# A change to a kernel

A Trainium2 kernel in raw Bass. Each change is traced through the code before it is run; then its result is given, and at the end why.

## The inputs

From the reference program:

~~~python
kernel_name = 'mk_adaln_attn_ffn_d1_seqx_r4_30e63d'
~~~

The reference program's inputs, by name, type and shape:

~~~text
x: float32 [64, 64, 256]
cond_8: float32 [64, 8]
L0_cond_W_base: float32 [256, 256]
L0_cond_b_base: float32 [256]
L0_cond_As: float32 [8, 16, 256]
L0_cond_Bs: float32 [8, 256, 16]
L0_attn_q_w: float32 [256, 256]
L0_attn_k_w: float32 [256, 256]
L0_attn_v_w: float32 [256, 256]
L0_attn_o_w: float32 [256, 256]
L0_attn_cs_w1: float32 [64, 256]
L0_attn_cs_b1: float32 [64]
L0_attn_cs_w2: float32 [16, 64]
L0_attn_cs_b2: float32 [16]
L0_attn_decay_params: float32 [16, 16]
L0_cond2_weight: float32 [8, 256, 256]
L0_cond2_mask: float32 [256, 256]
L0_cond2_bias: float32 [256]
L0_ffn_ln1_g: float32 [256]
L0_ffn_ln1_b: float32 [256]
L0_ffn_ln2_g: float32 [256]
L0_ffn_ln2_b: float32 [256]
L0_ffn_Wq: float32 [256, 256]
L0_ffn_Wk: float32 [256, 256]
L0_ffn_Wv: float32 [256, 256]
L0_ffn_Wo: float32 [256, 256]
L0_ffn_Wg: float32 [256, 8]
L0_ffn_W1: float32 [8, 256, 1024]
L0_ffn_b1: float32 [8, 1024]
L0_ffn_W2: float32 [8, 1024, 256]
L0_ffn_b2: float32 [8, 256]
~~~

## The kernel

This version passes the check below. Parts that the changes do not touch are left out, as marked.

~~~python
import concourse.bass as bass
from concourse import mybir
from contextlib import ExitStack
F32 = mybir.dt.float32
F16 = mybir.dt.float16
BF16 = mybir.dt.bfloat16
U32 = mybir.dt.uint32
I32 = mybir.dt.int32
ALU = mybir.AluOpType
ACT = mybir.ActivationFunctionType
AX_X = mybir.AxisListType.X
P = 128
B, T, D = 64, 64, 256
H, DH = 16, 16
E, R = 8, 16
F = 1024
CH = D // P
FC = F // P
GB = 4
GT = GB * T
NG = B // GB
NT = GT // P
# ... lines 23 to 34 stand in the diff
WE = 2 * D * F // P
W2_AT = WE // 2
W_SCALE = 256.0
DC = 64
# ... lines 39 to 43 left out
def bass_adaln_attn_ffn(nc, x_t, cond_t, w_base, b_base, lora_a, lora_b, wq, wk, wv, wo, cs_w1, cs_b1, cs_w2,
                        cs_b2, decay, c2_w, c2_mask, c2_bias, ln1_g, ln1_b, ln2_g, ln2_b, fq, fk, fv, fo, fg,
                        fw, fb1, fb2, ident_in, pad_ids, out):
    with ExitStack() as ctx:
        def sb(name, shape, dt=F32):
            return ctx.enter_context(nc.sbuf_tensor(name, shape, dt))
# ... lines 50 to 56 stand in the diff
        def carve(shape, dt=F32):
            n = 1
            for k in shape[1:]:
                n *= k
            words = n * (2 if dt in (F16, BF16) else 4) // 4
            a = arena[:, taken[0]:taken[0] + words]
            taken[0] += words
            assert taken[0] <= E * WE
            if dt != F32:
                a = a.bitcast(dt)
            names = "abcdefg"[:len(shape) - 1]
            if len(names) > 1:
                a = a.rearrange(f"p ({' '.join(names)}) -> p {' '.join(names)}", **dict(zip(names[1:], shape[2:])))
            return a
        xs = nc.dram_tensor("rows_by_expert", [NROWS, ROW // 2], I32, kind="Internal").ap()
        w_split = nc.dram_tensor("w_split", [P, E * 2, 2, W2_AT], F16, kind="Internal").ap()
        w_base_s = carve([P, CH, D])
# ... lines 74 to 84 stand in the diff
        cond_all = sb("cond_all", [P, E, B])
        b_base_s = sb("b_base_s", [P, CH])
        cs_b1_s = sb("cs_b1_s", [DC, 1])
        cs_b2_s = sb("cs_b2_s", [P, CH])
# ... lines 89 to 104 left out
        xt = carve([P, CH, GT])
        lora_h = carve([P, GT])
        y0t = carve([P, CH, GT])
        cs_h = carve([P, GT])
        lc = carve([P, CH * GT])
        lam = carve([P, CH * GT])
        lam_first = carve([P, CH * GT])
        cum = carve([P, CH * GT])
        cum_mid = carve([P, CH * GB])
        cum_inv = carve([P, CH * GT])
        v_decay = carve([P, GB, NR * CH, PW])
        k_decay = carve([P, CH, GB, 2, T])
# ... lines 117 to 124 stand in the diff
        q_block = carve([P, CH, GB, NR, T])
        q_pair = carve([P, CH, GB, 2, T], BF16)
# ... lines 127 to 135 stand in the diff
        mv = sb("mv", [P, NT, 2])
        var_e = sb("var_e", [P, NT])
        rstd = sb("rstd", [P, NT])
        row_max = sb("row_max", [P, GB, CH * NR])
# ... lines 140 to 143 left out
        top_i = sb("top_i", [P, NT, 8], U32)
        top_f = sb("top_f", [P, NT, 8])
        ex = sb("ex", [P, NT, E])
        ex_sum = sb("ex_sum", [P, NT])
        two_sum = sb("two_sum", [P, NT])
        pick = sb("pick", [P, NT, 2, E])
# ... lines 150 to 156 stand in the diff
        ones = sb("ones", [P, P])
        picked = sb("picked", [P, NT, E])
        rank = sb("rank", [P, NT, E])
        tot = sb("tot", [P, NT, E])
        before = sb("before", [P, NT + 1, E])
        region0 = sb("region0", [P, E])
        slot = sb("slot", [P, K, NT, E])
        pos_f = sb("pos_f", [P, K, NT])
# ... lines 165 to 179 stand in the diff
        past_n = sb("past_n", [P, NJT, E])
        tile_e = sb("tile_e", [P, NJT])
        tile_first = sb("tile_first", [P, NJT])
        tile_row = sb("tile_row", [P, NJT])
        tile_e_i = sb("tile_e_i", [P, NJT], I32)
        tile_row_i = sb("tile_row_i", [P, NJT], I32)
        ones8 = sb("ones8", [P, E])
        b1_all = sb("b1_all", [P, E, FC])
        b2_f = probs[0:1, :, :, :, :].rearrange("p b c r t -> p (b c r t)")[:, 0:E * D].rearrange("p (e d) -> p e d", e=E)
# ... lines 189 to 199 stand in the diff
                 "xg_made xg_used x1_ready x1_kept z_ready z_kept var_made rstd_made hn_made ht_ready ht_kept "
                 "qb_ready qb_kept kb_ready kb_kept vb_ready vb_kept smax_ready max_kept shift_made st_ready p_kept "
                 "pv_ready ctx_kept ctxt_ready ctxt_kept wo_ready z2_kept acc_made mt_ready mt_kept gate_ready lg_made "
                 "logits_kept ex_made stage_in split_made split_out m_made rows_made ranks_ready ranks_kept pos_made scattered acc_out "
                 "pads_out tables_made zero_rows t_ready xt_kept h_ready h_kept hid_split hi_made "
                 "ye_ready ye_kept added ").split()
        names += [f"srows_in{k}" for k in range(UNROLL)] + [f"w_in{e}" for e in range(E)]
        s = {n: sem(n) for n in names}
        CONSTS = 21
        DECAY_STEPS = 8
# ... lines 210 to 216 stand in the diff
            (w_base_s, w_base), (lora_a_s, lora_a), (lora_b_s, lora_b), (wq_s, wq), (wk_s, wk), (wv_s, wv),
            (wo_s, wo), (fq_s, fq), (fk_s, fk), (fv_s, fv), (fo_s, fo), (cs_w1_s, cs_w1), (cs_w2_s, cs_w2),
            (fg_s, fg), (c2_w_s, c2_w), (c2_mask_s, c2_mask), (cs_b1_s, cs_b1), (cs_b2_s, cs_b2),
            (decay_s, decay), (b_base_s, b_base), (ident, ident_in), (b1_all, fb1), (b2_f, fb2)]
        @block.sync
        def _(sp):
            for n in names:
                if n not in software:
                    sp.sem_inc(s[n], START)
            for dst, src in loads:
                sp.dma_start(dst[:], src).then_inc(s["weights_in"], 16)
            for j, src in enumerate((ln1_g, ln1_b)):
                sp.dma_start(lng[:, j, :], src).then_inc(s["weights_in"], 16)
            sp.dma_start(c2_bias_s[:], c2_bias.partition_broadcast(P)).then_inc(s["weights_in"], 16)
            sp.dma_start(cond_all[:], cond_t.partition_broadcast(P)).then_inc(s["weights_in"], 16)
            for e in range(E):
                sp.dma_start(cond_er[e * R:(e + 1) * R, :], cond_t[e, :].partition_broadcast(R)).then_inc(s["weights_in"], 16)
            for j in range(2):
                sp.dma_start(ln2_rows[:, j, :], (ln2_g, ln2_b)[j].partition_broadcast(P)).then_inc(s["weights_in"], 16)
            sp.wait_ge(s["consts_made"], START + CONSTS)
            sp.dma_start(out[NTOK:NTOK + P, :], zeros[:, :]).then_inc(s["zero_rows"], 16)
            sp.dma_start(pad_row[:, ID_AT:ID_AT + 2].bitcast(I32), pad_ids).then_inc(s["zero_rows"], 16)
            sp.dma_start(xt[:, :, :], x_t[:, :, 0:GT]).then_inc(s["xt_in"], 16)
            def weights_in(i):
                sp.wait_ge(s["split_made"], START + i)
                sp.dma_start(stage[:, :], fw[:, bass.ds(i, 1), :].rearrange("p e w -> p (e w)")).then_inc(s["stage_in"], 16)
            def halves_out(i):
                sp.wait_ge(s["split_made"], START + i + 1)
                sp.dma_start(w_split[:, bass.ds(i, 1), :, :].rearrange("p e s w -> p (e s) w"),
                             halves[:, :, :]).then_inc(s["split_out"], 16)
            def x_in(i):
                sp.wait_ge(s["x1t_kept"], START + i)
                sp.dma_start(xt[:, :, :], x_t[:, :, bass.ds(i * GT, GT)]).then_inc(s["xt_in"], 16)
            weights_in(0)
            x_in(1)
            with sp.Fori(2, NG) as i:
# ... lines 253 to 288 stand in the diff
            nc.gpsimd.memset(par_mask[:], 1.0).then_inc(s["consts_made"], 1)
            nc.gpsimd.memset(causal[:], 1.0).then_inc(s["consts_made"], 1)
            nc.gpsimd.memset(same_head[:], 1.0).then_inc(s["consts_made"], 1)
# ... lines 292 to 295 left out
            nc.gpsimd.memset(pad_row[:], 0.0).then_inc(s["consts_made"], 1)
            nc.gpsimd.memset(ones_h[:], 1.0).then_inc(s["consts_made"], 1)
# ... lines 298 to 306 left out
            pool.wait_ge(s["consts_made"], START + 18)
            nc.gpsimd.affine_select(out=lower[:, :], in_=lower[:, :], compare_op=ALU.is_gt, fill=0.0,
                                    base=0, pattern=[[1, P]], channel_multiplier=-1).then_inc(s["consts_made"], 1)
            pool.wait_ge(s["consts_made"], START + 19)
            for half in range(2):
                rows_ = slice(half * T, half * T + T)
                nc.gpsimd.affine_select(out=causal[rows_, :], in_=causal[rows_, :], compare_op=ALU.is_ge, fill=0.0,
                                        base=0, pattern=[[1, T]], channel_multiplier=-1).then_inc(s["consts_made"], 1)
                pool.wait_ge(s["consts_made"], START + 20 + half)
            pool.wait_ge(s["consts_made"], START + CONSTS)
            pool.wait_ge(s["mask_done"], START + 6)
            G = nc.gpsimd
            def then(ins, name, i, k):
                ins.then_inc(s[name], 1)
                pool.wait_ge(s[name], i * 2 + (START + k))
            def tick(n):
                pool.wait_ge(s["ticks"], START + n)
                G.tensor_tensor(pool_tick[:, 0:1], pool_tick[:, 1:2], pool_tick[:, 1:2], ALU.mult).then_inc(s["ticks"], 1)
            def first_norm(i):
                pool.wait_ge(s["var_made"], START + i * 2 + 1)
                G.tensor_tensor(rstd[:], var_e[:], expo[:], ALU.pow).then_inc(s["rstd_made"], 1)
            def scale_weights(i):
                pool.wait_ge(s["stage_in"], START + i * 16 + 16)
                then(G.tensor_tensor(stage[:, :], stage[:, :], scale_w[:, 0:1].to_broadcast([P, W2_AT]), ALU.mult), "split_steps", i, 1)
            def split_weights(i):
                pool.wait_ge(s["split_out"], START + i * 16)
                then(G.tensor_tensor(halves[:, 0, :], stage[:, :], scale_w[:, 1:2].to_broadcast([P, W2_AT]), ALU.add), "split_steps", i, 2)
                G.tensor_tensor(halves[:, 1, :], stage[:, :], halves[:, 0, :], ALU.subtract).then_inc(s["split_made"], 1)
            def shifts(i):
                for b in range(GB):
                    pool.wait_ge(s["max_kept"], START + i * GB + b + 1)
                    if b >= 2:
                        pool.wait_ge(s["st_ready"], START + i * GB + b - 1)
                    G.tensor_tensor(shift[:, b % 2, :, :], row_max[:, b, :].unsqueeze(2).to_broadcast([P, CH * NR, T]),
                                    diag_ones[:, :].unsqueeze(1).to_broadcast([P, CH * NR, T]), ALU.mult).then_inc(s["shift_made"], 1)
            def second_norm(i):
                pool.wait_ge(s["var_made"], START + i * 2 + 2)
                G.tensor_tensor(rstd[:], var_e[:], expo[:], ALU.pow).then_inc(s["rstd_made"], 1)
                pool.wait_ge(s["hn_made"], START + i * (2 * NT) + 2 * NT)
                then(G.tensor_tensor(m_tm[:, :, :], hn[:, :, :], ln2_rows[:, 0, :].unsqueeze(1).to_broadcast([P, NT, D]), ALU.mult), "row_steps", i, 1)
                G.tensor_tensor(m_tm[:, :, :], m_tm[:, :, :], ln2_rows[:, 1, :].unsqueeze(1).to_broadcast([P, NT, D]), ALU.add).then_inc(s["m_made"], 1)
            def expert_rows(i):
                pool.wait_ge(s["m_made"], START + i + 1)
                pool.wait_ge(s["scattered"], 16 + i * (K * NT * 16))
                then(G.tensor_tensor(rows[:, :, 0:D], m_tm[:, :, :], scale_w[:, 1:2].unsqueeze(2).to_broadcast([P, NT, D]), ALU.add), "row_steps", i, 2)
                G.tensor_tensor(rows[:, :, D:2 * D], m_tm[:, :, :], rows[:, :, 0:D], ALU.subtract).then_inc(s["rows_made"], 1)
            def scatter(i):
                pool.wait_ge(s["rows_made"], START + i + 1)
                pool.wait_ge(s["pos_made"], START + i + 1)
                tick(i)
                for t in range(NT):
                    for k in range(K):
                        G.indirect_dma_start(out=xs[:, :], out_offset=bass.IndirectOffsetOnAxis(ap=pos_u[:, k, t:t + 1], axis=0),
                                             in_=rows[:, t, :].bitcast(I32), in_offset=None).then_inc(s["scattered"], 16)
# ... lines 361 to 371 left out
            pool.wait_ge(s["zero_rows"], START + 32)
            pool.wait_ge(s["mask_done"], START + 6)
            G.indirect_dma_start(out=xs[:, :], out_offset=bass.IndirectOffsetOnAxis(ap=alone_pos[:, :], axis=0),
                                 in_=pad_row[:, :].bitcast(I32), in_offset=None).then_inc(s["scattered"], 16)
            G.indirect_dma_start(out=out[:, :], out_offset=bass.IndirectOffsetOnAxis(ap=pad_row[:, ID_AT:ID_AT + 2].bitcast(U32), axis=0),
                                 in_=zeros[:, :], in_offset=None, compute_op=ALU.add).then_inc(s["added"], 16)
            groups(0, finish=False, send=False)
            groups(1, send=False)
            with pool.Fori(2, NG) as h:
                groups(h)
            second_norm(NG - 1)
# ... lines 383 to 400 stand in the diff
                return nc.tensor.matmul(o, l, r, start=first, stop=last, skip_group_check=True)
            def wait(name, v):
                pe.wait_ge(s[name], START + v)
# ... lines 404 to 407 left out
            def project(o, w, x):
                for n in range(CH):
                    for c in range(CH):
                        last = mm(o[:, n * GT:(n + 1) * GT], w[:, c, n * P:(n + 1) * P], x[:, c, :], c == 0, c == CH - 1)
                return last
            def project_tokens(o, w, x):
                for t in range(NT):
                    for c in range(CH):
                        last = mm(o[:, t * D:(t + 1) * D], x[:, c, t * P:(t + 1) * P], w[:, c, :], c == 0, c == CH - 1)
                return last
            def to_features(o, x):
                for c in range(CH):
                    for t in range(NT):
                        last = nc.tensor.transpose(o[:, c * GT + t * P:c * GT + (t + 1) * P], x[:, t, c * P:(c + 1) * P], ident[:, :])
                return last
            def lora(i):
                wait("xt_in", i * 16 + 16)
                wait("s_kept", i * GB)
                for c in range(CH):
                    last = mm(bank[0][:, 0:GT], lora_a_s[:, c, :], xt[:, c, :], c == 0, c == CH - 1)
# ... lines 428 to 438 left out
            def decay_first(i):
                wait("y0_kept", i + 1)
                wait("x1t_kept", i)
# ... lines 442 to 477 left out
            def x1_to_tokens(i):
                wait("x1t_kept", i + 1)
# ... lines 480 to 483 left out
                last.then_inc(s["x1_ready"], 1)
            def mixed(i, g):
# ... lines 486 to 492 left out
                last.then_inc(s["z_ready"] if g == E - 1 else s["xg_used"], 1)
            def first_norm(i):
                wait("x1_kept", i + 1)
                wait("hn_made", i * (2 * NT) + NT)
                to_features(bank[5], hn).then_inc(s["ht_ready"], 1)
            def softmax_operands(i):
                wait("ht_kept", i + 1)
                wait("logits_kept", i)
                project(bank[6], fq_s, ht).then_inc(s["qb_ready"], 1)
                wait("ctxt_kept", i)
                project(bank[7], fk_s, ht).then_inc(s["kb_ready"], 1)
                wait("z_kept", i + 1)
                project_tokens(bank[4], fv_s, ht).then_inc(s["vb_ready"], 1)
# ... lines 506 to 539 left out
            def context_to_features(i):
                wait("p_kept", i * GB + GB)
                wait("ctx_kept", i * NT + NT)
                to_features(bank[7], ctxn).then_inc(s["ctxt_ready"], 1)
            def context_projection(i):
                wait("ctxt_kept", i + 1)
                project_tokens(bank[4], fo_s, ctx_t).then_inc(s["wo_ready"], 1)
# ... lines 547 to 549 left out
            def gating(i):
# ... lines 551 to 554 left out
                last.then_inc(s["gate_ready"], 1)
            def ranks(i):
                wait("lg_made", i + 1)
                pk = picked[:, :, :].rearrange("p t e -> p (t e)")
                mm(bank[3][:, 0:NT * E], lower[:, :], pk, True, True)
                mm(bank[3][:, NT * E:2 * NT * E], ones[:, :], pk, True, True).then_inc(s["ranks_ready"], 1)
# ... lines 561 to 625 left out
            wait("ranks_kept", NG)
            wait("mt_kept", NG)
            wait("tables_made", 3)
# ... lines 629 to 680 stand in the diff
                act.wait_ge(s[name], START + v)
            A = nc.scalar.activation
            wait("weights_in", W_IN)
            A(base_t[:, :], decay_s[:, :], ACT.Tanh, scale=0.5).then_inc(s["derived"], 1)
# ... lines 685 to 692 left out
            def keep_y0(i):
                wait("y0_ready", i + 1)
                wait("q_ready", i)
                for o in range(CH):
                    last = A(y0t[:, o, :], bank[1][:, o * GT:(o + 1) * GT], ACT.Identity, bias=b_base_s[:, o:o + 1])
                last.then_inc(s["y0_kept"], 1)
            def keep_decay_first(i):
                wait("cs1_ready", i + 1)
                A(cs_h[0:DC, :], bank[2][0:DC, 0:GT], ACT.Tanh, bias=cs_b1_s[:, :]).then_inc(s["cs1_kept"], 1)
            def keep_decay_second(i):
                wait("cs2_ready", i + 1)
                wait("k_kept", i)
                for c in range(CH):
                    last = A(lc[:, c * GT:(c + 1) * GT], bank[0][:, c * GT:(c + 1) * GT], ACT.Tanh, scale=0.5, bias=half_b2[:, c:c + 1])
# ... lines 707 to 711 left out
            def keep_y(i):
                wait("y_ready", i + 1)
                wait("o_ready", i)
                nc.scalar.copy(yt[:, :, :], bank[1][:, :].rearrange("p (c t) -> p c t", c=CH)).then_inc(s["y_kept"], 1)
            def keep_x1(i):
                wait("acc_out", i * 16)
                wait("x1_ready", i + 1)
                nc.scalar.copy(acc[:, :, :], bank[5][:, :].rearrange("p (t d) -> p t d", t=NT)).then_inc(s["x1_kept"], 1)
            def keep_norm(i):
                wait("ht_ready", i + 1)
                wait("gate_ready", i)
                for c in range(CH):
                    last = A(ht[:, c, :], bank[5][:, c * GT:(c + 1) * GT], ACT.Identity, scale=lng[:, 0, c:c + 1], bias=lng[:, 1, c:c + 1])
                last.then_inc(s["ht_kept"], 1)
# ... lines 726 to 735 left out
            def keep_softmax_values(i):
                wait("vb_ready", i + 1)
                wait("pv_ready", i * NT)
                keep_values(bank[4], v_pair).then_inc(s["vb_kept"], 1)
            def exponentials(i, b):
                wait("st_ready", i * GB + b + 1)
                A(probs[:, b, :, :, :].rearrange("p c r t -> p (c r t)"), bank[7 if b % 2 == 0 else 4][:, :], ACT.Exp,
                  scale=float(DH) ** -0.5).then_inc(s["p_kept"], 1)
# ... lines 744 to 749 left out
            def router(i):
                wait("lg_made", i + 1)
                A(ex[:, :, :], lg[:, :, :], ACT.Exp).then_inc(s["ex_made"], 1)
            def put_out(i):
                wait("acc_made", i + 1)
                act.dma_start(out[bass.ds(i * GT, GT), :].rearrange("(n p) d -> p n d", p=P), acc[:, :, :]).then_inc(s["acc_out"], 16)
            def groups(i, finish=True, begin=True):
# ... lines 757 to 769 left out
                if begin:
                    keep_y(i)
# ... lines 772 to 780 left out
            keep_y(0)
# ... lines 782 to 787 left out
            put_out(NG - 1)
            wait("tables_made", 3)
            wait("split_made", NG)
# ... lines 791 to 804 stand in the diff
                hidden(i, False)
        @block.vector
        def _(dve):
            V = nc.vector
            steps = {"setup_steps": 0, "decay_steps": 0, "ffn_steps": 0, "route_steps": 0, "table_steps": 0}
            def wait(name, v):
                dve.wait_ge(s[name], (16 if name in software else START) + v)
            def then(ins, name, base=0):
                steps[name] += 1
                ins.then_inc(s[name], 1)
                dve.wait_ge(s[name], base + (START + steps[name]))
            def step(ins):
                then(ins, "setup_steps")
            def tick():
                V.tensor_copy(tick_s[:, 0:1], tick_s[:, 1:2])
# ... lines 820 to 822 left out
            V.memset(region0[:, :], 0.0)
# ... lines 824 to 826 left out
            V.memset(scale_w[:, 0:1], W_SCALE)
            V.memset(scale_w[:, 1:2], 0.0)
            V.tensor_copy(pid[:, :], pid_u[:, :])
            V.tensor_copy(id_h[:, :], ident[:, :])
# ... lines 831 to 837 stand in the diff
            step(V.tensor_scalar(b2_f[:, :, :], b2_f[:, :, :], W_SCALE, None, ALU.mult))
            step(V.tensor_copy(b2_s[:, 0, :, :], b2_f[:, :, :]))
            step(V.tensor_tensor(b2_s[:, 1, :, :], b2_f[:, :, :], b2_s[:, 0, :, :], ALU.subtract))
            for half in range(2):
                rows_ = slice(half * T, half * T + T)
                V.memset(same_head[rows_, 1 - half, :], 0.0)
                V.memset(v_pair[rows_, :, :, PV + half:PV + half + 1], 1.0)
                V.tensor_copy(diag_ones[rows_, :], ident[rows_, rows_]).then_inc(s["mask_done"], 1)
            V.tensor_reduce(par_mask[:, 0:1], ident[:, :].rearrange("p (q a f) -> p q a f", a=2, f=DH)[:, :, 0, :], mybir.AxisListType.XY, ALU.add).then_inc(s["mask_done"], 1)
            V.tensor_reduce(par_mask[:, 1:2], ident[:, :].rearrange("p (q a f) -> p q a f", a=2, f=DH)[:, :, 1, :], mybir.AxisListType.XY, ALU.add).then_inc(s["mask_done"], 1)
            V.tensor_scalar(half_b2[:], cs_b2_s[:], 0.5, None, ALU.mult).then_inc(s["mask_done"], 1)
            step(V.tensor_tensor(c2_w_s[:, :, :, :], c2_w_s[:, :, :, :],
                                 c2_mask_s[:, :, :].unsqueeze(2).to_broadcast([P, CH, E, D]), ALU.mult))
            wait("derived", 1)
            step(V.tensor_scalar(base_t[:, :], base_t[:, :], 0.5, 0.5, ALU.mult, ALU.add))
            V.tensor_scalar(base_11[:, :], base_t[:, :], 1.1, None, ALU.mult)
            V.tensor_scalar(base_01[:, :], base_t[:, :], 0.1, None, ALU.mult).then_inc(s["mask_done"], 1)
            wait("mask_done", 6)
            def keep_lora(i):
                wait("lora_ready", i + 1)
                wait("y0_ready", i)
                V.scalar_tensor_tensor(out=lora_h[:, :].rearrange("p (b t) -> p b t", t=T), in0=bank[0][:, 0:GT].rearrange("p (b t) -> p b t", t=T),
                                       scalar=LORA_SCALE, in1=cond_er[:, bass.ds(i * GB, GB)].unsqueeze(2).to_broadcast([P, GB, T]),
                                       op0=ALU.mult, op1=ALU.mult).then_inc(s["lora_kept"], 1)
            def decays(i):
# ... lines 863 to 876 left out
                first = cum[:, :].rearrange("p (n t) -> p n t", t=T)[:, :, 0:HALF]
# ... lines 878 to 896 left out
            def keep_scores(i, b):
                wait("s_ready", i * GB + b + 1)
                wait("y_ready", i)
                V.tensor_tensor(s_decay[:, b, :, :, :].rearrange("p c r t -> p (c r) t"),
                                bank[3 * (b % 2)][:, :].rearrange("p (n t) -> p n t", t=T),
                                causal[:, :].unsqueeze(1).to_broadcast([P, CH * NR, T]), ALU.mult).then_inc(s["s_kept"], 1)
            def keep_x1t(i):
                wait("o_ready", i + 1)
                wait("xg_made", i * E)
                wait("x1_ready", i)
                V.tensor_tensor(x1t[:, :, :], bank[2][:, :].rearrange("p (c t) -> p c t", c=CH), xt[:, :, :], ALU.add).then_inc(s["x1t_kept"], 1)
            def mix_operand(i, g):
                if g == 0:
                    wait("x1t_kept", i + 1)
                if g >= 2:
                    wait("xg_used", i * (E - 1) + g - 1)
                else:
                    wait("z_ready", i)
                V.tensor_tensor(xg[:, g % 2, :, :].rearrange("p c (b t) -> p c b t", t=T),
                                x1t[:, :, :].rearrange("p c (b t) -> p c b t", t=T),
                                cond_all[:, g, bass.ds(i * GB, GB)].unsqueeze(1).unsqueeze(3).to_broadcast([P, CH, GB, T]), ALU.mult).then_inc(s["xg_made"], 1)
            def ffn_step(ins, i):
                then(ins, "ffn_steps", i * FFN_STEPS)
            def norm(i, k):
# ... lines 921 to 927 left out
                V.tensor_scalar(var_e[:, :], mv[:, :, 1], EPS, None, ALU.add).then_inc(s["var_made"], 1)
            def normalise(i, k):
                wait("rstd_made", i * 2 + k + 1)
                wait("ht_ready", i + k)
                for t in range(NT):
                    V.tensor_scalar(hn[:, t, :], z[:, t, :], mv[:, t, 0:1], rstd[:, t:t + 1], ALU.subtract, ALU.mult).then_inc(s["hn_made"], 1)
            def keep_z(i):
                steps["ffn_steps"] = 0
                wait("z_ready", i + 1)
                V.tensor_tensor(z[:, :, :], bank[4][:, :].rearrange("p (t d) -> p t d", t=NT),
                                c2_bias_s[:, :].unsqueeze(1).to_broadcast([P, NT, D]), ALU.add).then_inc(s["z_kept"], 1)
# ... lines 939 to 958 left out
            def keep_weighted(i, t):
# ... lines 960 to 963 left out
                V.tensor_tensor(ctxn[:, t, :].rearrange("p (h a f) -> p h a f", a=2, f=DH),
                                pv[:, :, 0:PV].rearrange("p h (a f) -> p h a f", a=2),
                                sum_inv[:, t, :, :].unsqueeze(3).to_broadcast([P, CH * NR, 2, DH]), ALU.mult).then_inc(s["ctx_kept"], 1)
            def keep_z2(i):
                wait("wo_ready", i + 1)
                V.tensor_tensor(z[:, :, :], bank[4][:, :].rearrange("p (t d) -> p t d", t=NT), z[:, :, :], ALU.add).then_inc(s["z2_kept"], 1)
                wait("z2_kept", i + 1)
                norm(i, 1)
            def finish_z2(i):
                normalise(i, 1)
                wait("x1_kept", i + 1)
                V.tensor_tensor(acc[:, :, :], acc[:, :, :], z[:, :, :], ALU.add).then_inc(s["acc_made"], 1)
            def keep_logits(i):
                wait("gate_ready", i + 1)
                V.tensor_copy(lg[:, :, :], bank[6][:, 0:NT * E].rearrange("p (t e) -> p t e", e=E)).then_inc(s["logits_kept"], 1)
            def route(i):
# ... lines 980 to 997 left out
                V.tensor_tensor(picked[:, :, :], pick[:, :, 0, :], pick[:, :, 1, :], ALU.add).then_inc(s["lg_made"], 1)
                wait("lg_made", i + 1)
            def rank_rows(i):
# ... lines 1001 to 1009 left out
                wait("scattered", i * (K * NT * 16))
# ... lines 1011 to 1086 left out
            finish_z2(NG - 1)
            keep_logits(NG - 1)
            route(NG - 1)
            rank_rows(NG - 1)
# ... lines 1091 to 1101 stand in the diff
            link(V.tensor_tensor(past[:, :, :], tiles_to[:, :].unsqueeze(1).to_broadcast(bc_e),
                                 tile_j[:, :].unsqueeze(2).to_broadcast(bc_e), ALU.is_le))
            link(V.tensor_tensor(past_n[:, :, :], past[:, :, :], n_tiles[:, :].unsqueeze(1).to_broadcast(bc_e), ALU.mult))
# ... lines 1105 to 1111 stand in the diff
            link(V.tensor_scalar(tile_e[:, :], tile_e[:, :], float(E - 1), None, ALU.min))
# ... lines 1113 to 1151 stand in the diff
            keep_y(NI - 1, UNROLL - 1, expert(NI - 1, UNROLL - 1), False)
def kernel(x, cond_8, L0_cond_W_base, L0_cond_b_base, L0_cond_As, L0_cond_Bs, L0_attn_q_w, L0_attn_k_w, L0_attn_v_w,
           L0_attn_o_w, L0_attn_cs_w1, L0_attn_cs_b1, L0_attn_cs_w2, L0_attn_cs_b2, L0_attn_decay_params,
# ... lines 1155 to 1164 left out
    arrays = {
# ... lines 1166 to 1174 left out
        "cs_w2": np.repeat(t(L0_attn_cs_w2), DH, axis=1),
# ... lines 1176 to 1193 left out
    order = ("x_t cond_t w_base b_base lora_a lora_b wq wk wv wo cs_w1 cs_b1 cs_w2 cs_b2 decay c2_w c2_mask c2_bias "
             "ln1_g ln1_b ln2_g ln2_b fq fk fv fo fg fw fb1 fb2 ident_in pad_ids").split()
# ... lines 1196 to 1200 left out
~~~

## The check

Each version is built for the chip and then run in the instruction-level simulator with its race detector on. The run must end, and the outputs must be finite and agree with the reference within bounds. A version can fail by a data race, a semaphore race, a deadlock, NaN or inf, wrong values, a read of memory that it has not written, or a refusal by the build. The simulator fills memory that was never written with NaN and refuses most reads of bytes that still belong to an earlier tile. The race detector takes semaphore waits and drains, with what follows from them, as order. Queue order serves between TensorE's matmuls and transposes, except in the row-tile case below; on another engine it does not order a compute instruction's write after an earlier compute instruction's read, whatever the distance. It also counts as data races, when nothing orders them, two engines on one PSUM bank and 32-partition quadrant, reads included; two matmuls from different row tiles of one tiling mode into one bank and quadrant; and two Pool instructions in which different Q7 cores both read or both write the same 16 partitions, the cores being counted from each operand's start partition. A wait on an engine's compute instruction covers its earlier compute instructions. Most reads of SBUF or PSUM bytes last written under another tensor's name are refused, padding included.

## Change 1, to the kernel above

~~~diff
--- before.py
+++ after.py
@@ -23,12 +23,16 @@
 NR = 4
 NTOK = B * T
 K = 2
-REGION = NTOK + P
-NROWS = E * REGION + P
-NJ = NTOK * K // P + E
+ST = 2
+TB = ST * P
+REGION = NTOK + TB
+NROWS = E * REGION + TB
+NJ = NTOK * K // TB + E
 UNROLL = 4
 NI = NJ // UNROLL
 NJT = NJ + UNROLL
+NK = NTOK // TB + 1
+HC = 4
 G_AT = 2 * D
 ID_AT = G_AT + 2 * E
 ROW = ID_AT + 2
@@ -50,7 +54,7 @@
         def sem(name):
             return ctx.enter_context(nc.semaphore(name))
         bank = [ctx.enter_context(nc.psum_tensor(f"bank{i}", [P, 512], F32)) for i in range(8)]
-        tbank = [b[:, 0:2 * CH * P // 2].bitcast(F16) for b in bank[6:8]]
+        tbank = [b[:, :].bitcast(F16).rearrange("p (q t) -> p q t", t=TB) for b in bank[6:8]]
         w_all = sb("w_all", [P, E, 2, 2, W2_AT], F16)
         arena = w_all[:, :, :, :, :].rearrange("p e k s w -> p (e k s w)").bitcast(F32)
         taken = [0]
@@ -74,11 +78,9 @@
         lora_a_s = carve([P, CH, P])
         lora_b_s = carve([P, D])
         wq_s, wk_s, wv_s, wo_s = [carve([P, CH, D]) for n in ("wq_s", "wk_s", "wv_s", "wo_s")]
-        fq_s, fk_s, fv_s, fo_s = [carve([P, CH, D]) for n in ("fq_s", "fk_s", "fv_s", "fo_s")]
         cs_w1_s = sb("cs_w1_s", [P, CH, DC])
         cs_w2_s = sb("cs_w2_s", [DC, D])
         fg_s = sb("fg_s", [P, CH, E])
-        c2_w_s = carve([P, CH, E, D])
         c2_mask_s = sb("c2_mask_s", [P, CH, D])
         c2_bias_s = sb("c2_bias_s", [P, D])
         cond_er = sb("cond_er", [P, B])
@@ -117,8 +119,10 @@
         q_decay = carve([P, CH, GB, NR, T])
         s_decay = carve([P, GB, CH, NR, T])
         yt = carve([P, CH, GT])
+        c2_w_s = carve([P, CH, E, D])
+        xg = carve([P, 2, CH, GT])
         x1t = carve([P, CH, GT])
-        xg = carve([P, 2, CH, GT])
+        fq_s, fk_s, fv_s, fo_s = [carve([P, CH, D]) for n in ("fq_s", "fk_s", "fv_s", "fo_s")]
         ht = carve([P, CH, GT])
         v_pair = carve([P, GB, NR * CH, PW])
         k_pair = carve([P, CH, GB, 2, T])
@@ -127,9 +131,9 @@
         k_block = carve([P, CH, GB, NR, T], BF16)
         probs = carve([P, GB, CH, NR, T])
         ctx_t = carve([P, CH, GT])
-        hn = sb("hn", [P, NT, D])
-        z = sb("z", [P, NT, D])
-        ctxn = sb("ctxn", [P, NT, D])
+        hn = carve([P, NT, D])
+        z = carve([P, NT, D])
+        ctxn = carve([P, NT, D])
         tick_s = sb("tick_s", [P, 2])
         pool_tick = sb("pool_tick", [P, 2])
         stats = sb("stats", [P, NT, 6])
@@ -150,7 +154,8 @@
         m_tm = sb("m_tm", [P, NT, D])
         acc = sb("acc", [P, NT, D])
         stage = sb("stage", [P, W2_AT])
-        halves = sb("halves", [P, 2, W2_AT], F16)
+        hid_s = sb("hid_s", [P, 2, 2, FC, TB], F16)
+        halves = hid_s[:, 0, :, :, :].rearrange("p s f t -> p s (f t)")
         rows = sb("rows", [P, NT, ROW], F16)
         ln2_rows = sb("ln2_rows", [P, 2, D])
         lower = sb("lower", [P, P])
@@ -165,15 +170,15 @@
         pos_u = sb("pos_u", [P, K, NT], U32)
         tok_g = sb("tok_g", [P, NT])
         pad_row = sb("pad_row", [P, ROW], F16)
-        pad_pos = sb("pad_pos", [P, E], U32)
+        pad_at = sb("pad_at", [P, E], I32)
         alone_pos = sb("alone_pos", [P, 1], U32)
-        pad_pos_f = sb("pad_pos_f", [P, E])
+        pad_at_f = sb("pad_at_f", [P, E])
         pid_u = sb("pid_u", [P, 1], I32)
         pid = sb("pid", [P, 1])
-        tile_k = sb("tile_k", [P, NTOK // P + 1])
+        tile_k = sb("tile_k", [P, NK])
         tile_ku = sb("tile_ku", [P, NJT], I32)
         tile_j = sb("tile_j", [P, NJT])
-        cmp_k = sb("cmp_k", [P, E, NTOK // P + 1])
+        cmp_k = sb("cmp_k", [P, E, NK])
         n_tiles = sb("n_tiles", [P, E])
         tiles_to = sb("tiles_to", [P, E])
         past = sb("past", [P, NJT, E])
@@ -189,11 +194,10 @@
         b2_s = sb("b2_s", [1, 2, E, D], F16)
         ones_h = sb("ones_h", [1, P], F16)
         id_h = sb("id_h", [P, P], F16)
-        srows = sb("srows", [P, UNROLL, ROW], F16)
-        sxt = sb("sxt", [P, 2, 2 * CH, P], F16)
-        hid = stage[:, :].rearrange("p (k f t) -> p k f t", k=2, f=FC)
-        hid_s = halves[:, :, :].rearrange("p s w -> p (s w)").rearrange("p (k s f t) -> p k s f t", k=2, s=2, f=FC)
-        ys = sb("ys", [P, 2, D])
+        srows = sb("srows", [P, UNROLL, ST, ROW], F16)
+        sxt = sb("sxt", [P, 2, 2 * CH, TB], F16)
+        hid = stage[:, :].rearrange("p (f t) -> p f t", f=FC)
+        ys = sb("ys", [P, ST, D])
         names = ("weights_in xt_in consts_made mask_done derived setup_steps decay_steps ffn_steps route_steps table_steps row_steps split_steps ticks "
                  "lora_ready lora_kept y0_ready y0_kept cs1_ready cs1_kept cs2_ready lc_kept v_ready v_kept "
                  "k_ready k_kept q_ready q_kept s_ready s_kept y_ready y_kept o_ready x1t_kept "
@@ -210,7 +214,7 @@
         FFN_STEPS = 6
         ROUTE_STEPS = 18
         START = 1
-        software = ("scattered", "added", "pads_out")
+        software = ("scattered", "added")
         HALF = T // 2
         block = ctx.enter_context(nc.Block())
         loads = [
@@ -253,36 +257,54 @@
                 x_in(i)
                 halves_out(i - 2)
                 weights_in(i - 1)
+            def expert_in(e):
+                sp.dma_start(w_all[:, e, :, :, :], w_split[:, 2 * e:2 * e + 2, :, :]).then_inc(s[f"w_in{e}"], 16)
             halves_out(NG - 2)
             weights_in(NG - 1)
+            sp.wait_ge(s["split_out"], START + (NG - 1) * 16)
+            sp.wait_ge(s["x1t_kept"], START + NG)
+            sp.wait_ge(s["stage_in"], START + NG * 16)
+            for e in range(3):
+                expert_in(e)
+            sp.wait_ge(s["z_ready"], START + NG)
+            expert_in(3)
+            sp.wait_ge(s["x1_ready"], START + NG)
+            sp.wait_ge(s["ht_kept"], START + NG)
+            sp.wait_ge(s["vb_ready"], START + NG)
+            expert_in(4)
             halves_out(NG - 1)
             sp.wait_ge(s["split_out"], START + NG * 16)
-            sp.wait_ge(s["acc_out"], START + NG * 16)
+            sp.wait_ge(s["acc_made"], START + NG)
+            sp.wait_ge(s["gate_ready"], START + NG)
+            for e in range(5, E):
+                expert_in(e)
+            sp.wait_ge(s["zero_rows"], START + 32)
             sp.wait_ge(s["scattered"], 16 + NG * K * NT * 16)
-            sp.wait_ge(s["lg_made"], START + NG)
-            sp.wait_ge(s["gate_ready"], START + NG)
-            sp.wait_ge(s["rows_made"], START + NG)
-            sp.wait_ge(s["zero_rows"], START + 32)
-            sp.wait_ge(s["xt_in"], START + NG * 16)
+            sp.wait_ge(s["tables_made"], START + 1)
+            pads = pad_row[:, :].bitcast(I32)
             for e in range(E):
-                sp.dma_start(w_all[:, e, :, :, :], w_split[:, 2 * e:2 * e + 2, :, :]).then_inc(s[f"w_in{e}"], 16)
-                if e == 0:
-                    sp.wait_ge(s["pads_out"], E * 16)
-                    sp.wait_ge(s["tables_made"], START + 2)
+                at = sp.value_load(pad_at[0:1, e:e + 1], min_val=0, max_val=E * REGION)
+                for n in range(ST):
+                    sp.dma_start(xs[bass.ds(at + n * P, P), :], pads).then_inc(s["pads_out"], 16)
+            sp.dma_start(xs[E * REGION + P:NROWS, :], pads).then_inc(s["pads_out"], 16)
+            sp.wait_ge(s["pads_out"], START + (E * ST + 1) * 16)
+            sp.wait_ge(s["tables_made"], START + 3)
             def load(i, k):
                 j = i * UNROLL + k
                 row = sp.value_load(tile_row_i[0:1, bass.ds(j, 1)], min_val=0, max_val=E * REGION)
-                sp.dma_start(srows[:, k, :].bitcast(I32), xs[bass.ds(row, P), :]).then_inc(s[f"srows_in{k}"], 16)
+                sp.dma_start(srows[:, k, :, :].bitcast(I32),
+                             xs[bass.ds(row, TB), :].rearrange("(n p) w -> p n w", p=P)).then_inc(s[f"srows_in{k}"], 16)
             for k in range(UNROLL):
                 load(0, k)
             with sp.Fori(1, NI) as i:
                 for k in range(UNROLL):
-                    sp.wait_ge(s["added"], 16 + (i * UNROLL + (k - UNROLL + 1)) * 16)
+                    sp.wait_ge(s["added"], 16 + (i * UNROLL + (k - UNROLL + 1)) * (ST * 16))
                     load(i, k)
-            sp.wait_ge(s["added"], 16 + (NJ - UNROLL + 1) * 16)
+            sp.wait_ge(s["added"], 16 + (NJ - UNROLL + 1) * (ST * 16))
             load(NI, 0)
-            sp.wait_ge(s["added"], 16 + NJ * 16)
+            sp.wait_ge(s["added"], 16 + NJ * ST * 16)
             sp.wait_ge(s["srows_in0"], START + (NI + 1) * 16)
+            sp.wait_ge(s["acc_out"], START + NG * 16)
         W_IN = 16 * (len(loads) + 2 + 2 + E + 2)
         @block.gpsimd
         def _(pool):
@@ -383,18 +405,16 @@
             scatter(NG - 2)
             expert_rows(NG - 1)
             scatter(NG - 1)
-            pool.wait_ge(s["tables_made"], START + 1)
-            for e in range(E):
-                G.indirect_dma_start(out=xs[:, :], out_offset=bass.IndirectOffsetOnAxis(ap=pad_pos[:, e:e + 1], axis=0),
-                                     in_=pad_row[:, :].bitcast(I32), in_offset=None).then_inc(s["pads_out"], 16)
             with pool.Fori(0, NI) as i:
                 for k in range(UNROLL):
-                    j = i * UNROLL + k
-                    pool.wait_ge(s["added"], 16 + j * 16)
-                    pool.wait_ge(s["ye_kept"], START + j + 1)
-                    tick(NG + j)
-                    G.indirect_dma_start(out=out[:, :], out_offset=bass.IndirectOffsetOnAxis(ap=srows[:, k, ID_AT:ID_AT + 2].bitcast(U32), axis=0),
-                                         in_=ys[:, k % 2, :], in_offset=None, compute_op=ALU.add).then_inc(s["added"], 16)
+                    for st in range(ST):
+                        j = i * (UNROLL * ST) + (k * ST + st)
+                        pool.wait_ge(s["added"], 16 + j * 16)
+                        pool.wait_ge(s["ye_kept"], START + j + 1)
+                        tick(NG + j)
+                        G.indirect_dma_start(out=out[:, :],
+                                             out_offset=bass.IndirectOffsetOnAxis(ap=srows[:, k, st, ID_AT:ID_AT + 2].bitcast(U32), axis=0),
+                                             in_=ys[:, st, :], in_offset=None, compute_op=ALU.add).then_inc(s["added"], 16)
         @block.tensor
         def _(pe):
             def mm(o, l, r, first, last):
@@ -629,52 +649,54 @@
             def transposes(i, k):
                 wait(f"srows_in{k % UNROLL}", (i + k // UNROLL) * 16 + 16)
                 for q in range(2 * CH):
-                    last = nc.tensor.transpose(tbank[k % 2][:, q * P:(q + 1) * P], srows[:, k % UNROLL, q * P:(q + 1) * P], id_h[:, :])
+                    for st in range(ST):
+                        last = nc.tensor.transpose(tbank[k % 2][:, q, st * P:(st + 1) * P],
+                                                   srows[:, k % UNROLL, st, q * P:(q + 1) * P], id_h[:, :])
                 last.then_inc(s["t_ready"], 1)
             def up(i, k, e, first):
                 j = i * UNROLL + k
                 x = sxt[:, k % 2, :, :]
                 wait("xt_kept", j + 1)
-                for hf in range(2):
-                    if not (first and k < 2):
-                        wait("h_kept", i * (2 * UNROLL) + (2 * k + hf - 3))
-                    for f in range(4):
-                        o = bank[2 * (k % 2) + hf][:, f * P:(f + 1) * P]
-                        at = (hf * 4 + f) * P
-                        n = 0
+                for n in range(HC):
+                    if not (first and k == 0):
+                        wait("h_kept", j * HC + (n + 1 - HC))
+                    for f in range(2 * n, 2 * n + 2):
+                        o = bank[n][:, (f % 2) * TB:(f % 2 + 1) * TB]
                         for c in range(CH):
                             for ws, xsi in ((0, 0), (0, 1), (1, 0)):
-                                w = w_all[:, bass.ds(e, 1), 0, ws, c * F + at:c * F + at + P].rearrange("p o w -> p (o w)")
-                                last = mm(o, w, x[:, xsi * CH + c, :], n == 0, n == 5)
-                                n += 1
+                                w = w_all[:, bass.ds(e, 1), 0, ws, c * F + f * P:c * F + (f + 1) * P].rearrange("p o w -> p (o w)")
+                                last = mm(o, w, x[:, xsi * CH + c, :], c == 0 and ws == 0 and xsi == 0, c == CH - 1 and ws == 1)
                     last.then_inc(s["h_ready"], 1)
-            def down(i, k, e):
+            def down(i, k, e, first):
                 j = i * UNROLL + k
-                wait("hid_split", j * 2 + 2)
-                o = bank[4 + k % 2][:, 0:D]
-                for sp_ in range(2):
-                    mm(o, ones_h[:, :], b2_s[:, sp_, bass.ds(e, 1), :].rearrange("p o w -> p (o w)"), sp_ == 0, False)
-                for f in range(FC):
-                    for ws, hs in ((0, 0), (0, 1), (1, 0)):
-                        w = w_all[:, bass.ds(e, 1), 1, ws, f * D:(f + 1) * D].rearrange("p o w -> p (o w)")
-                        last = mm(o, hid_s[:, k % 2, hs, f, :], w, False, f == FC - 1)
-                last.then_inc(s["ye_ready"], 1)
+                if not first:
+                    wait("ye_kept", j * ST)
+                wait("hid_split", j * HC + HC)
+                for st in range(ST):
+                    o = bank[4 + st][:, 0:D]
+                    for half in range(2):
+                        mm(o, ones_h[:, :], b2_s[:, half, bass.ds(e, 1), :].rearrange("p o w -> p (o w)"), half == 0, False)
+                    for f in range(FC):
+                        for ws, hs in ((0, 0), (0, 1), (1, 0)):
+                            w = w_all[:, bass.ds(e, 1), 1, ws, f * D:(f + 1) * D].rearrange("p o w -> p (o w)")
+                            last = mm(o, hid_s[:, k % 2, hs, f, st * P:(st + 1) * P], w, False, f == FC - 1 and ws == 1)
+                    last.then_inc(s["ye_ready"], 1)
             def expert(i, k):
-                j = i * UNROLL + k
-                return pe.value_load(tile_e_i[0:1, bass.ds(j, 1)], min_val=0, max_val=E - 1)
+                return pe.value_load(tile_e_i[0:1, bass.ds(i * UNROLL + k, 1)], min_val=0, max_val=E - 1)
             def body(i, first):
+                e = {k: expert(i, k) for k in range(0 if first else -1, UNROLL)}
                 for k in range(UNROLL):
-                    up(i, k, expert(i, k), first)
+                    up(i, k, e[k], first)
                     transposes(i, k + 1)
                     if not (first and k == 0):
-                        down(i, k - 1, expert(i, k - 1))
+                        down(i, k - 1, e[k - 1], first and k == 1)
             for e in range(E):
                 wait(f"w_in{e}", 16)
             transposes(0, 0)
             body(0, True)
             with pe.Fori(1, NI) as i:
                 body(i, False)
-            down(NI - 1, UNROLL - 1, expert(NI - 1, UNROLL - 1))
+            down(NI - 1, UNROLL - 1, expert(NI - 1, UNROLL - 1), False)
         @block.scalar
         def _(act):
             def wait(name, v):
@@ -791,14 +813,15 @@
             wait("split_out", NG * 16)
             def hidden(i, first):
                 for k in range(UNROLL):
-                    e = act.value_load(tile_e_i[0:1, bass.ds(i * UNROLL + k, 1)], min_val=0, max_val=E - 1)
-                    for hf in range(2):
-                        wait("h_ready", i * (2 * UNROLL) + 2 * k + hf + 1)
-                        if not (first and k < 2):
-                            wait("hid_split", i * (2 * UNROLL) + (2 * k + hf - 3))
-                        for f in range(4):
-                            last = A(hid[:, k % 2, hf * 4 + f, :], bank[2 * (k % 2) + hf][:, f * P:(f + 1) * P], ACT.Gelu_apprx_tanh,
-                                     scale=1.0 / W_SCALE, bias=b1_all[:, bass.ds(e, 1), hf * 4 + f])
+                    j = i * UNROLL + k
+                    e = act.value_load(tile_e_i[0:1, bass.ds(j, 1)], min_val=0, max_val=E - 1)
+                    for n in range(HC):
+                        wait("h_ready", j * HC + (n + 1))
+                        if not (first and k == 0):
+                            wait("hid_split", j * HC + (n + 1 - HC))
+                        for f in range(2 * n, 2 * n + 2):
+                            last = A(hid[:, f, :], bank[n][:, (f % 2) * TB:(f % 2 + 1) * TB], ACT.Gelu_apprx_tanh,
+                                     scale=1.0 / W_SCALE, bias=b1_all[:, bass.ds(e, 1), f])
                         last.then_inc(s["h_kept"], 1)
             hidden(0, True)
             with act.Fori(1, NI) as i:
@@ -831,7 +854,7 @@
             V.tensor_copy(tile_j[:, :], tile_ku[:, :])
             step(V.tensor_copy(iota8[:, :], iota8u[:, :]))
             V.tensor_scalar(alone_pos[:, :], pid[:, :], float(E * REGION), None, ALU.add)
-            V.tensor_scalar(tile_k[:, :], tile_j[:, 0:NTOK // P + 1], float(P), None, ALU.mult)
+            V.tensor_scalar(tile_k[:, :], tile_j[:, 0:NK], float(TB), None, ALU.mult)
             step(V.tensor_scalar(region0[:, :], iota8[:, :], float(REGION), None, ALU.mult))
             step(V.tensor_scalar(tok_g[:, :], tile_j[:, 0:NT], float(P), None, ALU.mult))
             step(V.tensor_scalar(tok_g[:, :], tok_g[:, :], pid[:, 0:1], None, ALU.add))
@@ -1091,11 +1114,10 @@
             def link(ins):
                 then(ins, "table_steps")
             count = before[:, 0, :]
-            link(V.tensor_tensor(pad_pos_f[:, :], count, region0[:, :], ALU.add))
-            link(V.tensor_scalar(pad_pos_f[:, :], pad_pos_f[:, :], pid[:, 0:1], None, ALU.add))
-            V.tensor_copy(pad_pos[:, :], pad_pos_f[:, :]).then_inc(s["tables_made"], 1)
-            link(V.tensor_tensor(cmp_k[:, :, :], count.unsqueeze(2).to_broadcast([P, E, NTOK // P + 1]),
-                                 tile_k[:, :].unsqueeze(1).to_broadcast([P, E, NTOK // P + 1]), ALU.is_gt))
+            link(V.tensor_tensor(pad_at_f[:, :], count, region0[:, :], ALU.add))
+            V.tensor_copy(pad_at[:, :], pad_at_f[:, :]).then_inc(s["tables_made"], 1)
+            link(V.tensor_tensor(cmp_k[:, :, :], count.unsqueeze(2).to_broadcast([P, E, NK]),
+                                 tile_k[:, :].unsqueeze(1).to_broadcast([P, E, NK]), ALU.is_gt))
             link(V.tensor_reduce(n_tiles[:, :], cmp_k[:, :, :], AX_X, ALU.add))
             link(V.tensor_tensor_scan(tiles_to[:, :], ones8[:, :], n_tiles[:, :], 0.0, ALU.mult, ALU.add))
             bc_e = [P, NJT, E]
@@ -1105,7 +1127,7 @@
             V.tensor_reduce(tile_e[:, :], past[:, :, :], AX_X, ALU.add)
             link(V.tensor_reduce(tile_first[:, :], past_n[:, :, :], AX_X, ALU.add))
             link(V.tensor_tensor(tile_row[:, :], tile_j[:, :], tile_first[:, :], ALU.subtract))
-            link(V.tensor_scalar(tile_row[:, :], tile_row[:, :], float(P), None, ALU.mult))
+            link(V.tensor_scalar(tile_row[:, :], tile_row[:, :], float(TB), None, ALU.mult))
             link(V.scalar_tensor_tensor(out=tile_row[:, :], in0=tile_e[:, :], scalar=float(REGION), in1=tile_row[:, :],
                                         op0=ALU.mult, op1=ALU.add))
             link(V.tensor_scalar(tile_row[:, :], tile_row[:, :], float(E * REGION), None, ALU.min))
@@ -1113,39 +1135,40 @@
             V.tensor_copy(tile_row_i[:, :], tile_row[:, :]).then_inc(s["tables_made"], 1)
             V.tensor_copy(tile_e_i[:, :], tile_e[:, :]).then_inc(s["tables_made"], 1)
             wait("tables_made", 3)
-            def keep_xt(i, k):
+            def keep_xt(i, k, first):
                 j = i * UNROLL + k
                 wait("t_ready", j + 1)
-                if not (isinstance(i, int) and j < 2):
-                    wait("h_ready", 2 * j - 2)
-                V.tensor_copy(sxt[:, k % 2, :, :], tbank[k % 2][:, :].rearrange("p (q t) -> p q t", t=P)).then_inc(s["xt_kept"], 1)
-            def split_hidden(i, k, hf, first):
+                if not (first and k < 2):
+                    wait("h_ready", j * HC - HC)
+                V.tensor_copy(sxt[:, k % 2, :, :], tbank[k % 2][:, :, :]).then_inc(s["xt_kept"], 1)
+            def split_hidden(i, k, n, first):
                 j = i * UNROLL + k
-                fs = slice(hf * 4, hf * 4 + 4)
-                wait("h_kept", 2 * j + hf + 1)
+                fs = slice(2 * n, 2 * n + 2)
+                wait("h_kept", j * HC + (n + 1))
                 if not (first and k < 2):
-                    wait("ye_ready", j - 1)
-                V.tensor_copy(hid_s[:, k % 2, 0, fs, :], hid[:, k % 2, fs, :]).then_inc(s["hi_made"], 1)
-                wait("hi_made", 2 * j + hf + 1)
-                V.tensor_tensor(hid_s[:, k % 2, 1, fs, :], hid[:, k % 2, fs, :], hid_s[:, k % 2, 0, fs, :], ALU.subtract).then_inc(s["hid_split"], 1)
+                    wait("ye_ready", j * ST - ST)
+                V.tensor_copy(hid_s[:, k % 2, 0, fs, :], hid[:, fs, :]).then_inc(s["hi_made"], 1)
+                wait("hi_made", j * HC + (n + 1))
+                V.tensor_tensor(hid_s[:, k % 2, 1, fs, :], hid[:, fs, :], hid_s[:, k % 2, 0, fs, :], ALU.subtract).then_inc(s["hid_split"], 1)
             def keep_y(i, k, e, first):
-                j = i * UNROLL + k
-                wait("ye_ready", j + 1)
-                if not (first and k < 2):
-                    wait("added", (j - 1) * 16)
-                gate = srows[:, k % UNROLL, G_AT:ID_AT].bitcast(F32)[:, bass.ds(e, 1)]
-                V.tensor_scalar(ys[:, k % 2, :], bank[4 + k % 2][:, 0:D], gate, 1.0 / W_SCALE, ALU.mult, ALU.mult).then_inc(s["ye_kept"], 1)
+                for st in range(ST):
+                    j = i * (UNROLL * ST) + (k * ST + st)
+                    wait("ye_ready", j + 1)
+                    if not first:
+                        wait("added", (j + 1 - ST) * 16)
+                    gate = srows[:, k % UNROLL, st, G_AT:ID_AT].bitcast(F32)[:, bass.ds(e, 1)]
+                    V.tensor_scalar(ys[:, st, :], bank[4 + st][:, 0:D], gate, 1.0 / W_SCALE, ALU.mult, ALU.mult).then_inc(s["ye_kept"], 1)
             def expert(i, k):
                 return dve.value_load(tile_e_i[0:1, bass.ds(i * UNROLL + k, 1)], min_val=0, max_val=E - 1)
             def body(i, first):
                 for k in range(UNROLL):
-                    split_hidden(i, k, 0, first)
-                    keep_xt(i, k + 1)
-                    split_hidden(i, k, 1, first)
+                    for n in range(HC):
+                        split_hidden(i, k, n, first)
+                    keep_xt(i, k + 1, first)
                     if not (first and k == 0):
-                        keep_y(i, k - 1, expert(i, k - 1), first)
+                        keep_y(i, k - 1, expert(i, k - 1), first and k == 1)
             wait("split_out", NG * 16)
-            keep_xt(0, 0)
+            keep_xt(0, 0, True)
             body(0, True)
             with dve.Fori(1, NI) as i:
                 body(i, False)
~~~

### Trace

1. The hunks in order.
- Constants: TB=256, REGION=4352, NROWS=35072, NJ=40, NI=10, NJT=44, NK=17, HC=4.
- `tbank` becomes all of banks 6 and 7 as F16 [P,4,256].
- `fq_s`..`fo_s` and `c2_w_s` are carved later, `xg` before `x1t`.
- `hn`, `z`, `ctxn` move into the arena, which aliases `w_all`.
- `halves` becomes a view of `hid_s[:, 0]`.
- `pad_at` (I32) replaces `pad_pos`; `tile_k`, `cmp_k` shrink.
- `srows`, `sxt` double; `hid` is single-buffered in `stage`; `ys` is indexed by `st`.
- `pads_out` leaves `software`.
- SP: expert loads in three stages, pad rows by plain DMA, loads of 256 rows.
- Pool: pad scatter removed, two adds per tile.
- PE, ACT, DVE: banks 0-3 by `n`, banks 4-5 by `st`, counts in HC and ST.

2. SBUF space, bytes per partition. `w_all` is 131072. Added: `hid_s` 16384 less `halves` 8192; `srows` 4×2×546×2=8736 against 4368; `sxt` 4096 against 2048; total +14608. Removed: three tiles of 2048 and about 576 of tables. Net about +7900. Printed tiles sum to about 188,700; lines 89-104 and 140-143 are left out, so no total can be formed against the roughly 208 KiB the Trainium skill gives in "SBUF — State Buffer".

3. Arena offsets in words; expert e covers 4096e to 4096(e+1). `w_base_s` 0-512, loras to 1024, `wq_s`..`wo_s` to 3072, `xt` to 3584, then `lora_h`, `y0t`, `cs_h` to 4608, `lc`..`cum_inv` to 7176. PW is not printed; with a=PW: `v_decay` ends 7176+32a, `k_decay`, `q_decay`, `s_decay`, `yt` end 12808+32a, `c2_w_s` ends 16904+32a, `xg` 17928+32a, `x1t` 18440+32a, `fq_s`..`fo_s` 20488+32a, `ht` 21000+32a. `ctxn` is rearranged with a=2, f=16, so PV=32, and column `PV + half` forces a≥34, 32a≥1088. With a=34 the end: `v_pair` 23176, `k_pair` 24200, `q_block` 26248, `q_pair` 26760, `k_block` 27784, `probs` 29832, `ctx_t` 30344, three new tiles 31880, under 32768.

4. Experts 0-2 (words 0-12288) hold first-attention buffers only, since `s_decay` ends at 13384 or later. `sp.wait_ge(s["x1t_kept"], START + NG)` follows `o_ready` NG on PE, which sits after the y products; `keep_x1t` itself reads `xt`. A wait on a compute instruction covers earlier compute instructions of that engine, so these readers are closed. The split data for pieces 0-14 is covered by `split_out` ≥ 1+15×16; expert 4 needs pieces 8, 9.

5. Expert 3 (12288-16384) holds the tail of `s_decay`, `yt` and the head of `c2_w_s`. `yt` is read by the o projection, covered by step 4; `c2_w_s` by `mixed`, covered by `z_ready` NG.

6. Expert 4 (16384-20480). With a=34: `c2_w_s` to 17992, `xg` to 19016, `x1t` to 19528, `fq_s` to 20040, `fk_s` to 20552. Readers: `mixed`, `mix_operand` (via `z_ready`), `x1_to_tokens` (`x1_ready`), and the `fq_s`, `fk_s` projections, all before `vb_ready`. Could `fo_s`, read later by `context_projection`, fall inside? It starts at 19976+32a ≥ 21064, inside expert 5.

7. Experts 5-7 wait on `acc_made` NG and `gate_ready` NG. `z` is last read in `finish_z2`, the `acc_made` instruction; `ctxn`, `fo_s`, `probs` readers precede `wo_ready`, then `keep_z2`. Is `hn` closed? Pool's `second_norm` reads `hn[:, :, :]` after `hn_made`. The old `rows_made` wait now comes, as `scattered`, only after the loads. The remaining chain is `m_made` → PE transposes of `m_tm` (`mt_ready`) → `mt_kept` → `gating` → `gate_ready`. Lines 547-554 are left out. The names and `keep_norm`'s `wait("gate_ready", i)` before rewriting `ht` fit that chain, and the printed lines show no conflict. `b2_f` in `probs` is read only at setup.

8. Deadlock on SP? `halves_out(NG-1)` waits `split_made`, issued after the `vb_ready` wait; the earlier `halves_out(NG-2)` already went out, so Pool's `split_weights(15)` needs only `split_out` 15×16. `split_out` ≥ 1+240 is waited while exactly 15 DMAs exist, so it is unambiguous. `acc_made` NG needs `x1_kept`, which needs `acc_out` from ACT, not from SP.

9. Removed waits. `acc_out` NG moved to the end: does `put_out(15)` race the adds to `out`? ACT issues `put_out(NG-1)`, then goes to `hidden`; issuing waits for nothing. The first add waits `ye_kept` 1 ← `ye_ready` ← `hid_split` ← `h_kept` and `srows_in`. Before, SP waited `acc_out` ≥ 1+256 ahead of `load(0, k)` and all `w_in`, so the order came through SP. Now SP waits on it only last. The last observed `acc_out` wait is `keep_x1(15)`: `wait("acc_out", 15*16)`, which covers 15 stores only. The printed ACT lines after `put_out(NG - 1)` wait on `tables_made`, `split_made`, `split_out`. PE waits `ranks_kept`, `mt_kept`, `tables_made`. Pool's tail (hunk at 383) holds no `acc_out` wait. Rows 3840-4095 of `out` are written by the ACT DMA and read-modify-written by the Pool `indirect_dma_start(out=out[:, :], compute_op=ALU.add)` with nothing between. The Trainium skill, "DMA: Bandwidth & Descriptors", states that only the completion semaphore orders DMAs and that a plain write beside an accumulate can be lost. DVE lines 1011-1086 are left out; the printed lines leave this pair unordered.

10. Pad rows. SP writes `xs[at : at+256]`, at = region+count, after `scattered` full count; count ≤ 4096, so each stays in its region. The tail 34944-35072 complements the `alone_pos` scatter. `pads_out` is now pre-incremented, wait 1+17×16 matches. `out` row NTOK.. ids repeat across `st`, but each add waits for the previous one.

11. PE loop. `up(j)` chunk n waits `h_kept` 4j+n-3, ACT's read of bank n for tile j-1. `transposes(j+1)` overwrites `tbank` of tile j-1 after `xt_kept` j+1. `down(j)` waits `ye_kept` 2j: banks 4, 5 freed; bank 5 is written while DVE reads bank 4, different banks. Two groups per bank run one after the other and the data survives `first_mm`.

12. ACT/DVE. `hid` chunk n waits `hid_split` 4j+n-3. `hid_s` slot waits `ye_ready` 2j-2, both halves of tile j-2. `keep_xt(j)` waits `h_ready` 4j-4. `ys[st]` waits `added` 16+(j-1)×16, add j-2 done. Cycle test: `keep_xt(j+1)` needs `transposes(j+1)`, issued after `up(j)`, which needs only earlier splits; `load(j+1)` needs adds of tile j-3. The last trip uses `load(NI, 0)`, row clamped to 34816, fully padded. No cycle.

13. The one open pair is step 9: the final plain store into `out` against the first accumulating scatters, which follows from moving `acc_out` behind the loop. Space and `hn` rest on unseen lines and rank below. The forecast is a data race on DRAM `out`.

Verdict before the run: it fails with a data race (chance of passing: 27 in 100).

### Result

The version failed with a data race.

~~~text
RaceCondition: Single-core race (core 0)
READ(out) without proper synchronization with prior op WRITE(out) that updates acc_out to 257, but this READ only waited on acc_out >= 241. Both are SDMA packets (numbered per (queue, engine) ring, over the whole run, in the order their producers registered them): prior is packets on HWDGE queue of Activation (qActDynamicHW) engines 0,1,2,3,4,5,6,7,8,9,10,11,12,13,14,15 (#15 on engine 0); current is packet #69 on SWDGE queue 0 (qPoolDynamic) engine 0: different DMA queues, and nothing but a waited semaphore orders packets across queues. Remedy: wait the earlier DMA's semaphore before issuing t [cut]
Prior Instruction I-5521 : ACT DMACopy wait:S[acc_made]>=17 out=[dt.float32@out_set+983040:[[256, 128], [32768, 2], [1, 256]]] in=[dt.float32@acc_set:[[512, 128], [256, 2], [1, 256]]] queue=qActDynamicHW mode=Copy oob_is_err=True cce_op=AluOpType.bypass single_packet=False ant_dge_precooked=True  update:S[acc_out]+=16
Current Instruction I-903 :  PL DMACopy out=[dt.float32@out_set:[[256, 4224], [1, 256]]] in=[dt.float32@ys_set+256:[[512, 128], [1, 256]], dt.uint32@srows_set+1059:[[2120, 128], [1, 1]], R[Pool_last_index_901]] queue=qPoolDynamic mode=Copy oob_is_err=True cce_op=AluOpType.add single_packet=False ant_dge_precooked=False  update:S[added]+=16
~~~

## Trying a fix

Step 9 found it: the message's WRITE is `put_out`'s last store, taking `acc_out` to 257; its READ is Pool's accumulating add from `ys`, holding only `acc_out` >= 241. A repair must supply `acc_out` >= 257 before the adds; Pool's own queue, ahead of its loop, delays nothing on SP.

~~~diff
--- before.py
+++ after.py
@@ -406,4 +406,5 @@
             expert_rows(NG - 1)
             scatter(NG - 1)
+            pool.wait_ge(s["acc_out"], START + NG * 16)
             with pool.Fori(0, NI) as i:
                 for k in range(UNROLL):
~~~

START + NG * 16 is 257, reached only when all sixteen stores have landed, so every add in the loop follows them. ACT issues the last store before it enters `hidden`, and nothing that ACT waits for up to and including that store comes from Pool's work behind the new wait, so the new wait closes no cycle. It takes no memory. The remaining risk is a fault hidden behind the first: the arena reuse through left-out lines, the pad rows, or a count in the expert loop. The recounted printed waits hold. Chance of passing: 83 in 100.

The patched version passed the check.

The run confirms that the wait orders the last store before Pool's adds; the patched version was not run on a chip. It cures the fault and gives up only the overlap of that store with the first adds. "delays nothing on SP" is false: SP's loads from trip 1 on wait for `added`, so a late store holds them too. A wait on SP before `load(0, k)` would also serve.

## Why change 1 failed

The rule is that, across queues, only a waited completion semaphore orders two DMAs, from the message and from the Trainium skill, "DMA: Bandwidth & Descriptors". Before the change, SP's wait for 257 preceded the `w_in` and `srows` loads, on which `ye_kept` and so every add in the loop depends. By that page a chip can be harmed too: a late store would overwrite an added expert output, or be lost under the accumulate's write-back.

The trace in hindsight. Step 9 decided it, with the pair, the moved wait and the 15 stores covered.

Step 1 miscounts: SP loads the experts in four stages (0-2, 3, 4, 5-7), not three. Step 2 is false in several numbers. "4×2×546×2=8736 against 4368": ROW = 512+16+2 = 530, so 8480 against 4240, and the growth is 14480, not 14608. "about 576 of tables" omits the tiles sized by NJT (76 to 44), another 2944: 3520. "Net about +7900" is 4816. "Printed tiles sum to about 188,700" is too low: the printed `sb` tiles of the new version sum to about 202,500, still under 208 KiB.

Steps 3 to 6 rested on a lower bound for the unprinted PW, step 7 on left-out lines and names. The patched version differs from the failing one in one wait only, so space and `hn` are settled for build and simulator. No second fault showed.

To carry over. When a DMA-completion wait is moved later on a sequencer, list every access, on any queue or engine, that was ordered only through it, and recompute the highest count of that semaphore each still inherits. Check the last loop trip's store in particular, since in-loop waits of the form `i * 16` stop one short of it.
